# A change to a kernel

A Trainium2 kernel in raw Bass. Each change is traced through the code before it is run; then its result is given, and at the end why.

## The kernel

This version passes the check below. Parts that the changes do not touch are left out, as marked.

~~~python
import concourse.bass as bass
from concourse import mybir
from contextlib import ExitStack
import math
import numpy as np
F32 = mybir.dt.float32
I32 = mybir.dt.int32
F32R = mybir.dt.float32r
ALU = mybir.AluOpType
ACT = mybir.ActivationFunctionType
P = 128
EPS = 1e-5
# ... lines 13 to 15 left out
    def has(self, o):
        return not isinstance(self.base, int) or 0 <= 2 * self.base + self.j + o < self.items
    def reuses(self, o):
        return not isinstance(self.base, int) or 2 * self.base + self.j + o >= 2
    def item(self, o):
        return 2 * self.base + (self.j + o)
# ... lines 22 to 25 left out
def run_steps(eng, emit, items, ahead, after=0):
    for s in range(-ahead, 2):
        emit(Step(s // 2, s % 2, items))
    pairs = (items - ahead) // 2
    with eng.Fori(1, pairs) as i:
        emit(Step(i, 0, items))
        emit(Step(i, 1, items))
    for s in range(2 * pairs, items + after):
        emit(Step(s // 2, s % 2, items))
def attention(nc, x, wqkT, wvT, bqk, bv, phase, inv_wl, ident, x1):
    NB, S, D = x.shape
    TT, KT = S // P, D // P
# ... lines 38 to 42 left out
    with ExitStack() as ctx:
# ... lines 44 to 57 left out
        xin = [sb(f"xin{h}", [P, TT, D]) for h in range(2)]
# ... lines 59 to 83 left out
        xin_loaded = [sem(f"xin_loaded{h}") for h in range(2)]
# ... lines 85 to 101 left out
        def rows(t, b):
            return t[bass.ds(b, 1), :, :].rearrange("a (t p) d -> p (a t) d", p=P)
        block = ctx.enter_context(nc.Block())
        @block.sync
        def _(sp):
# ... lines 107 to 113 left out
            def emit(st):
                if st.has(3):
# ... lines 116 to 118 left out
                    sp.dma_start(xin[h][:, :, :], rows(x, st.item(3))).then_inc(xin_loaded[h], 16)
                if st.has(0):
# ... lines 121 to 123 left out
                    sp.dma_start(xres[h][:, :, :], rows(x, st.item(0))).then_inc(xres_loaded[h], 16)
                    for r in range(2):
                        sp.wait_ge(out_free[r], 2 * st.item(0) + 2)
                    sp.dma_start(rows(x1, st.item(0)), xout[h][:, :, :]).then_inc(stored[h], 16)
            run_steps(sp, emit, NB, 3)
            for h in range(2):
                sp.wait_ge(stored[h], 16 * (NB // 2))
        @block.gpsimd
        def _(pool):
            nc.gpsimd.memset(neg_half[:, :], -0.5).then_inc(consts_set, 1)
            pool.wait_ge(consts_set, 1)
            def emit(st):
# ... lines 136 to 140 left out
            run_steps(pool, emit, NB, 3)
        @block.vector
        def _(dve):
# ... lines 144 to 150 left out
            def emit(st):
# ... lines 152 to 188 left out
                if st.has(3):
                    h, n, b = st.half(3), st.turn(3), st.item(3)
                    dve.wait_ge(xin_loaded[h], 16 * (n + 1))
                    for t in range(TT):
                        nc.vector.bn_stats(stats[:, t, :], xin[h][:, t, :])
# ... lines 194 to 214 left out
                if st.has(3):
# ... lines 216 to 219 left out
                    for t in range(TT):
                        ins = nc.vector.tensor_scalar(xn[h][:, t, :], xin[h][:, t, :], mv[h][:, t, 0:1],
                                                      rstd[h][:, t:t + 1], ALU.subtract, ALU.mult)
                        ins.then_inc(xn_ready, 1)
            run_steps(dve, emit, NB, 3)
        @block.scalar
        def _(act):
            act.wait_ge(shift_set, 5)
            def emit(st):
# ... lines 229 to 255 left out
            run_steps(act, emit, NB, 3)
        @block.tensor
        def _(pe):
# ... lines 259 to 263 left out
            def emit(st):
# ... lines 265 to 314 left out
            run_steps(pe, emit, NB, 3)
def expert_ffn(nc, tag, x, weights, indices, experts, w1aT, w1b, w2aT, w2b, ident):
    D = x.shape[2]
# ... lines 318 to 322 left out
    NG, TT, KT = TOK // GRP, GRP // P, D // P
# ... lines 324 to 617 left out
def mamba(nc, x_in, out, w_in, conv_w, conv_b, norm_w, w_x, w_dt, b_dt, a_log, d_skip, w_out,
          pick_bc, sum_n, ident):
    NB, S, D = x_in.shape
# ... lines 621 to 625 left out
    TT, KT, CT = S // P, D // P, DI // P
# ... lines 627 to 645 left out
    with ExitStack() as ctx:
# ... lines 647 to 667 left out
        xin = sb("xin", [P, TT, D])
# ... lines 669 to 697 left out
        xin_loaded = sem("xin_loaded")
# ... lines 699 to 701 left out
        ms_done = sem("ms_done")
        rrms_done = sem("rrms_done")
        xl_ready = sem("xl_ready")
        res_ready = sem("res_ready")
        res_stored = sem("res_stored")
        xh_ready = sem("xh_ready")
        f_full = [sem(f"f_full{r}") for r in range(FB)]
        f_free = [sem(f"f_free{r}") for r in range(FB)]
        hT_ready = sem("hT_ready")
        u_tanh = sem("u_tanh")
        u_ready = sem("u_ready")
        z_tanh = sem("z_tanh")
        z_ready = sem("z_ready")
        xd_ready = sem("xd_ready")
        sp_in = sem("sp_in")
        sp_exp = sem("sp_exp")
        sp_ln = sem("sp_ln")
        sp_w = sem("sp_w")
        sp_steps = sem("sp_steps")
        du_ready = sem("du_ready")
        dt_ready = sem("dt_ready")
        bc_ready = sem("bc_ready")
        dt_spread = [sem(f"dt_spread{r}") for r in range(2)]
        du_spread = [sem(f"du_spread{r}") for r in range(2)]
        decay_ready = sem("decay_ready")
        drive_ready = sem("drive_ready")
        scanned = sem("scanned")
        weighed = sem("weighed")
        summed = sem("summed")
        y_read = sem("y_read")
        y_skip = sem("y_skip")
        gated = sem("gated")
        o_full = sem("o_full")
        o_read = sem("o_read")
        res_back = sem("res_back")
        stored = sem("stored")
        NW = 15
        def rows(t, b):
            return t[bass.ds(b, 1), :, :].rearrange("a (t p) d -> p (a t) d", p=P)
        def du_pair(h, i):
            return du_sb[1 + h if i else 0]
        def f_count(b, use):
            return F_PER[use % FB] * b + use // FB + 1
        def f_read(b, use):
            return len(range(use % FB, F_BC, FB)) * b + use // FB + 1
        def spread(b, q):
            return 16 * (BLK // 2 * b + q // 2 + 1)
        block = ctx.enter_context(nc.Block())
        @block.sync
        def _(sp):
            for dst, src in ((id_sb[:, :], ident), (win[:, :, :], w_in.rearrange("(k p) e -> p k e", p=P)),
                             (wx[:, :, :], w_x.rearrange("(k p) e -> p k e", p=P)),
                             (wdt[0:R, :], w_dt), (wout[:, :, :], w_out.rearrange("(k p) e -> p k e", p=P)),
                             (cw[:, :, :], conv_w), (cb[:, :], conv_b), (nw[:, :], norm_w), (bdt[:, :], b_dt),
                             (dsk[:, :], d_skip), (nega[:, :, :], a_log), (pick_s[:, :, :], pick_bc), (sum_q[:, :], sum_n)):
                sp.dma_start(dst, src).then_inc(w_loaded, 16)
            def spread_block(st, o, q):
                h, b = st.half(o), st.item(o)
                c, r = BLK * b + q, q % 2
                rows_q = slice(CH * (q % BPT), CH * (q % BPT) + CH)
                again = q >= 2 or st.has(o - 1)
                if q % (BLK // 2) == 0:
                    sp.wait_ge(dt_ready, 2 * b + q // (BLK // 2) + 1)
                if again:
                    sp.wait_ge(decay_ready, G * (c - 1))
                sp.dma_start(dt_rep[r][:, :], dt_sb[h][rows_q, q // BPT, :].unsqueeze(1).to_broadcast([CH, Q, S]))\
                    .then_inc(dt_spread[r], 16)
                if q % (BLK // 2) == 0:
                    sp.wait_ge(du_ready, 2 * b + q // (BLK // 2) + 1)
                if again:
                    sp.wait_ge(drive_ready, c - 1)
                sp.dma_start(du_rep[r][:, :],
                             du_pair(h, q // BPT // 2)[rows_q, q // BPT % 2, :].unsqueeze(1).to_broadcast([CH, Q, S]))\
                    .then_inc(du_spread[r], 16)
            def emit(st):
                if st.has(0) and not st.has(-1):
                    spread_block(st, 0, 0)
                    spread_block(st, 0, 1)
                for q in range(BLK):
                    if q < BLK - 2 and st.has(0):
# ... lines 782 to 804 stand in the diff
            nc.gpsimd.memset(neg_half[:, :], -0.5).then_inc(half_set, 1)
            pool.wait_ge(half_set, 1)
            def emit(st):
                for q in range(BLK):
                    if st.has(0):
                        h, b = st.half(0), st.item(0)
                        c = BLK * b + q
                        pool.wait_ge(scanned, c + 1)
                        if q == 0:
                            pool.wait_ge(bc_ready, 2 * G * (b + 1))
                        s = state[q % RING]
                        nc.gpsimd.tensor_tensor(s[:, :, :], s[:, :, :], bc_sb[h][:, G:2 * G, :],
                                                ALU.mult).then_inc(weighed, 1)
                    if st.has(1) and DT_AT + 1 <= q < DT_AT + 3:
                        h, b, i = st.half(1), st.item(1), q - DT_AT - 1
                        pair = slice(2 * i, 2 * i + 2)
                        pool.wait_ge(dt_ready, 2 * b + i + 1)
                        nc.gpsimd.tensor_tensor(du_pair(h, i)[:, :, :], dt_sb[h][:, pair, :], u_sb[h][:, pair, :],
                                                ALU.mult).then_inc(du_ready, 1)
                    if st.has(0) and q in (7, 11, 15):
                        h, c = st.half(0), (q - 7) // 4
# ... lines 826 to 841 stand in the diff
        @block.vector
        def _(dve):
            dve.wait_ge(w_loaded, 16 * 13)
            nc.vector.memset(wdt[R:RX, :], 0.0).then_inc(scaled, 1)
            nc.vector.memset(fr1[:, :, 0:PAD], 0.0).then_inc(scaled, 1)
            for r in range(2):
                nc.vector.memset(decay[r][:, :, 0:1], 0.0).then_inc(scaled, 1)
            nc.vector.tensor_scalar(cw[:, :, :], cw[:, :, :], 0.5, None, ALU.mult).then_inc(scaled, 1)
            nc.vector.tensor_scalar(cb[:, :], cb[:, :], 0.5, None, ALU.mult).then_inc(scaled, 1)
            nc.vector.tensor_scalar(win[:, :, DI:2 * DI], win[:, :, DI:2 * DI], 0.5, None,
                                    ALU.mult).then_inc(scaled, 1)
            dve.wait_ge(scaled, 5)
            for c in range(CT):
                for k in range(K):
                    nc.vector.tensor_scalar(tap[:, c, k, :], id_sb[:, :], cw[:, c, k:k + 1], None,
                                            ALU.mult).then_inc(scaled, 1)
            dve.wait_ge(a_ready, 1)
            nc.vector.tensor_scalar(nega[:, :, :], nega[:, :, :], -1.0, None, ALU.mult).then_inc(scaled, 1)
            def front(st, q):
                h, b = st.half(1), st.item(1)
                if 6 <= q < 6 + CT:
                    c = q - 6
                    r = c % 2
                    if c == 0 and st.reuses(1):
                        dve.wait_ge(o_full, 2 * (b - 1))
                    dve.wait_ge(u_tanh, CT * b + c + 1)
                    nc.vector.scalar_tensor_tensor(out=u_sb[h][:, c, :], in0=fr3[:, r, :], scalar=1.0,
                                                   in1=fr2[:, r, :], op0=ALU.add,
                                                   op1=ALU.mult).then_inc(u_ready, 1)
                for c in range(CT):
                    if Z_AT[c] + 1 == q:
                        use = F_Z[c]
                        dve.wait_ge(z_tanh, CT * b + c + 1)
                        nc.vector.scalar_tensor_tensor(out=z_sb[h][:, c, :], in0=z_sb[h][:, c, :], scalar=1.0,
                                                       in1=ps_f[use % FB][:, :], op0=ALU.add,
                                                       op1=ALU.mult).then_inc(f_free[use % FB], 1)
                if DT_AT + 1 <= q < DT_AT + 3:
                    i = q - DT_AT - 1
                    n = 2 * b + i
                    w = fr1[:, :, PAD:PAD + S]
                    dve.wait_ge(sp_w, n + 1)
                    nc.vector.scalar_tensor_tensor(out=w, in0=w, scalar=1.0, in1=fr2[:, :, :],
                                                   op0=ALU.subtract, op1=ALU.subtract).then_inc(sp_steps, 1)
                    dve.wait_ge(sp_steps, 2 * n + 1)
                    dve.wait_ge(sp_ln, n + 1)
                    nc.vector.tensor_tensor(w, fr3[:, :, :], w, ALU.subtract).then_inc(sp_steps, 1)
                    dve.wait_ge(sp_steps, 2 * n + 2)
                    nc.vector.scalar_tensor_tensor(out=dt_sb[h][:, 2 * i:2 * i + 2, :], in0=hT[:, :, :], scalar=0.0,
# ... lines 890 to 896 stand in the diff
                    dve.drain()
                    for t in range(TT):
                        ins = nc.vector.bn_aggr(mv[:, t, :], stats[:, t, :])
# ... lines 900 to 906 stand in the diff
                    nc.vector.tensor_tensor(ms_eps[:, :], ms_eps[:, :], mv[:, :, 1], ALU.mult).then_inc(ms_done, 1)
                    dve.wait_ge(ms_done, 3 * b + 2)
                    nc.vector.tensor_scalar(ms_eps[:, :], ms_eps[:, :], EPS, None, ALU.add).then_inc(ms_done, 1)
                    if st.has(1):
                        dve.wait_ge(f_full[1], f_count(b - 1, F_T + 1))
                    for t in range(TT):
                        ins = nc.vector.tensor_scalar(xl[:, t, :], xin[:, t, :], mv[:, t, 0:1], rstd[:, t:t + 1],
                                                      ALU.subtract, ALU.mult)
                    ins.then_inc(xl_ready, 1)
            def read_y(st, o, c):
                h, b = st.half(o), st.item(o)
                n = CT * b + c
                dve.wait_ge(summed, BLK // 2 * b + BPT // 2 * (c + 1))
                nc.vector.scalar_tensor_tensor(out=u_sb[h][:, c, :], in0=u_sb[h][:, c, :], scalar=dsk[:, c:c + 1],
                                               in1=ps_y[c % 2][:, :], op0=ALU.mult, op1=ALU.add).then_inc(y_read, 1)
                if c < CT - 1:
                    return
                dve.wait_ge(y_read, n + 1)
                nc.vector.tensor_tensor(u_sb[h][:, c, :], u_sb[h][:, c, :], z_sb[h][:, c, :],
                                        ALU.mult).then_inc(gated, 1)
            def emit(st):
                for q in range(BLK):
                    if st.has(0):
                        h, b = st.half(0), st.item(0)
                        c = BLK * b + q
                        s = state[q % RING]
                        dve.wait_ge(du_spread[q % 2], spread(b, q))
                        if q == 0:
                            dve.wait_ge(bc_ready, 2 * G * b + G)
                        if q >= RING or st.has(-1):
                            dve.wait_ge(summed, BLK // 2 * b + (q - RING) // 2 + 1)
                        nc.vector.tensor_tensor(s[:, :, :], du_rep[q % 2][:, :].unsqueeze(1).to_broadcast([P, G, S]),
                                                bc_sb[h][:, 0:G, :], ALU.mult).then_inc(drive_ready, 1)
                        dve.wait_ge(drive_ready, c + 1)
                        dve.wait_ge(decay_ready, G * (c + 1))
                        flat = s[:, :, :].rearrange("p g t -> p (g t)")
                        nc.vector.tensor_tensor_scan(flat, decay[q % 2][:, :, :].rearrange("p g t -> p (g t)"),
                                                     flat, 0.0, ALU.mult, ALU.add).then_inc(scanned, 1)
                    if q in (7, 11, 15) and st.has(0):
                        read_y(st, 0, (q - 7) // 4)
                    if q == 3 and st.has(-1):
                        read_y(st, -1, CT - 1)
                    if st.has(-1) and q in (5, 6):
                        b = st.item(-1)
                        v = q - 5
                        dve.wait_ge(res_back, 16 * (b + 1))
                        dve.wait_ge(o_full, 2 * b + v + 1)
                        nc.vector.tensor_tensor(x_new[:, 2 * v:2 * v + 2, :], x_new[:, 2 * v:2 * v + 2, :],
                                                ps_o[v][:, :].rearrange("p (t d) -> p t d", d=D),
                                                ALU.add).then_inc(o_read, 1)
                    if st.has(1):
                        front(st, q)
                    if st.has(2):
                        norm(st, q)
            run_steps(dve, emit, NB, 2, 1)
        @block.scalar
        def _(act):
            act.wait_ge(w_loaded, 16 * 13)
            nc.scalar.activation(nega[:, :, :], nega[:, :, :], ACT.Exp).then_inc(a_ready, 1)
            act.wait_ge(scaled, 8 + CT * K)
            def front(st, q):
                h, b = st.half(1), st.item(1)
                if q == 1:
                    for k in range(KT):
                        use = F_T + k
                        act.wait_ge(f_full[use % FB], f_count(b, use))
                        if k == 0 and st.has(0):
                            act.wait_ge(dt_ready, 2 * b)
                        nc.scalar.activation(hT[:, k, :], ps_f[use % FB][:, :], ACT.Copy,
                                             scale=nw[:, k:k + 1]).then_inc(f_free[use % FB], 1)
                if q in U_AT:
                    c = U_AT.index(q)
                    use = F_U[c]
                    act.wait_ge(f_full[use % FB], f_count(b, use))
                    nc.scalar.activation(fr1[:, c % 2, PAD:PAD + S], ps_f[use % FB][:, :],
                                         ACT.Copy).then_inc(f_free[use % FB], 1)
                if q in V_AT:
                    c = V_AT.index(q)
                    r = c % 2
                    use = F_V[c]
                    act.wait_ge(f_full[use % FB], f_count(b, use))
                    if c >= 2:
                        act.wait_ge(u_ready, CT * b + c - 1)
                    nc.scalar.activation(fr2[:, r, :], ps_f[use % FB][:, :], ACT.Identity,
                                         bias=cb[:, c:c + 1]).then_inc(f_free[use % FB], 1)
                    act.wait_ge(f_free[use % FB], f_read(b, use))
                    nc.scalar.activation(fr3[:, r, :], fr2[:, r, :], ACT.Tanh).then_inc(u_tanh, 1)
                for c in range(CT):
                    if Z_AT[c] == q:
                        use = F_Z[c]
                        act.wait_ge(f_full[use % FB], f_count(b, use))
                        if c == 0 and st.reuses(1):
                            act.wait_ge(gated, CT * (b - 1))
                        nc.scalar.activation(z_sb[h][:, c, :], ps_f[use % FB][:, :], ACT.Tanh).then_inc(z_tanh, 1)
                if q == X_AT:
                    use = F_X
                    act.wait_ge(f_full[use % FB], f_count(b, use))
                    if st.has(0):
                        act.wait_ge(bc_ready, 2 * G * b)
                    nc.scalar.activation(xd[:, :], ps_f[use % FB][0:RX, :], ACT.Copy).then_inc(f_free[use % FB], 1)
                if DT_AT <= q < DT_AT + 2:
                    i = q - DT_AT
                    n = 2 * b + i
                    for k in range(2):
                        c = 2 * i + k
                        use = F_DT + c
                        act.wait_ge(f_full[use % FB], f_count(b, use))
                        if i:
                            act.wait_ge(dt_ready, 2 * b + 1)
                        nc.scalar.activation(hT[:, k, :], ps_f[use % FB][:, :], ACT.Identity,
                                             bias=bdt[:, c:c + 1]).then_inc(f_free[use % FB], 1)
                    for k in range(2):
                        use = F_DT + 2 * i + k
                        act.wait_ge(f_free[use % FB], f_read(b, use))
                    nc.scalar.activation(fr2[:, :, :], hT[:, :, :], ACT.Abs).then_inc(sp_in, 1)
                    act.wait_ge(sp_in, n + 1)
                    nc.scalar.activation(fr2[:, :, :], fr2[:, :, :], ACT.Exp, scale=-1.0).then_inc(sp_exp, 1)
                    act.wait_ge(sp_exp, n + 1)
                    nc.scalar.activation(fr1[:, :, PAD:PAD + S], fr2[:, :, :], ACT.Identity,
                                         bias=1.0).then_inc(sp_w, 1)
                    nc.scalar.activation(fr3[:, :, :], fr2[:, :, :], ACT.Ln, bias=1.0).then_inc(sp_ln, 1)
                if q >= BC_AT:
                    for k in range(2):
                        g = 2 * (q - BC_AT) + k
                        use = F_BC + g
                        act.wait_ge(f_full[use % FB], f_count(b, use))
                        nc.scalar.activation(bc_sb[h][:, g, :], ps_f[use % FB][:, :], ACT.Copy).then_inc(bc_ready, 1)
            def decays(st, o, q):
                c = BLK * st.item(o) + q
                act.wait_ge(dt_spread[q % 2], spread(st.item(o), q))
                if q >= 2 or st.has(o - 1):
                    act.wait_ge(scanned, c - 1)
                for g in range(G):
                    nc.scalar.activation(decay[q % 2][:, g, 1:S], dt_rep[q % 2][:, 1:S], ACT.Exp,
                                         scale=nega[:, q, g:g + 1]).then_inc(decay_ready, 1)
            def emit(st):
                if st.has(0) and not st.has(-1):
                    decays(st, 0, 0)
                for q in range(BLK):
                    if q < BLK - 1 and st.has(0):
                        decays(st, 0, q + 1)
                    if q == BLK - 1 and st.has(1) and st.has(0):
# ... lines 1049 to 1055 stand in the diff
                        for t in range(TT):
                            nc.scalar.activation(xl[:, t, :], xl[:, t, :], ACT.Copy,
                                                 scale=rrms[:, t:t + 1]).then_inc(xh_ready, 1)
            run_steps(act, emit, NB, 2, 1)
        @block.tensor
        def _(pe):
            pe.wait_ge(w_loaded, 16 * 13)
            pe.wait_ge(scaled, 8 + CT * K)
            def take(st, use):
                b = st.item(1)
                if use >= FB:
                    if use - FB >= F_BC:
                        pe.wait_ge(bc_ready, 2 * G * b + use - FB - F_BC + 1)
                    else:
                        pe.wait_ge(f_free[use % FB], f_read(b, use - FB))
                elif st.has(0):
                    pe.wait_ge(bc_ready, 2 * G * b)
                return ps_f[use % FB]
            def project_in(st, use, e):
                f = take(st, use)
                for k in range(KT):
                    ins = nc.tensor.matmul(f[:, :], win[:, k, e * P:(e + 1) * P], hT[:, k, :],
                                           start=(k == 0), stop=(k == KT - 1))
                ins.then_inc(f_full[use % FB], 1)
            def front(st, q):
                h, b = st.half(1), st.item(1)
                if q == 1:
                    pe.wait_ge(xh_ready, TT * (b + 1))
                    for k in range(KT):
                        f = take(st, F_T + k)
                        for t in range(TT):
                            ins = nc.tensor.transpose(f[:, t * P:(t + 1) * P], xl[:, t, k * P:(k + 1) * P],
                                                      id_sb[:, :])
                        ins.then_inc(f_full[k % FB], 1)
                if q == U_AT[0]:
                    for k in range(KT):
                        pe.wait_ge(f_free[k], f_read(b, F_T + k))
                if q in U_AT:
                    c = U_AT.index(q)
                    project_in(st, F_U[c], c)
                if q in V_AT:
                    c = V_AT.index(q)
                    use = F_V[c]
                    f = take(st, use)
                    pe.wait_ge(f_free[F_U[c] % FB], f_read(b, F_U[c]))
                    for k in range(K):
                        ins = nc.tensor.matmul(f[:, :], tap[:, c, k, :], fr1[:, c % 2, k:k + S],
                                               start=(k == 0), stop=(k == K - 1))
                    ins.then_inc(f_full[use % FB], 1)
                for c in range(CT):
                    if Z_AT[c] == q:
                        project_in(st, F_Z[c], CT + c)
                if q == X_AT:
                    f = take(st, F_X)
                    pe.wait_ge(u_ready, CT * (b + 1))
                    for c in range(CT):
                        ins = nc.tensor.matmul(f[0:RX, :], wx[:, c, :], u_sb[h][:, c, :],
                                               start=(c == 0), stop=(c == CT - 1))
                    ins.then_inc(f_full[F_X % FB], 1)
                if DT_AT <= q < DT_AT + 2:
                    for c in (2 * (q - DT_AT), 2 * (q - DT_AT) + 1):
                        use = F_DT + c
                        f = take(st, use)
                        pe.wait_ge(f_free[F_X % FB], f_read(b, F_X))
                        nc.tensor.matmul(f[:, :], wdt[:, c * P:(c + 1) * P], xd[:, :], start=True,
                                         stop=True).then_inc(f_full[use % FB], 1)
                if q >= BC_AT:
                    for k in range(2):
                        g = 2 * (q - BC_AT) + k
                        use = F_BC + g
                        f = take(st, use)
                        nc.tensor.matmul(f[:, :], pick_s[:, g, :], xd[:, :], start=True,
                                         stop=True).then_inc(f_full[use % FB], 1)
            def sum_pair(st, o, q):
                b = st.item(o)
                tile = q // BPT
                if q % BPT == 0:
                    if tile >= 2:
                        pe.wait_ge(y_read, CT * b + tile - 1)
                    elif st.has(o - 1):
# ... lines 1136 to 1155 left out
            def emit(st):
# ... lines 1157 to 1165 left out
            run_steps(pe, emit, NB, 2, 1)
# ... lines 1167 to 1170 left out
def kernel(**inputs):
# ... lines 1172 to 1174 left out
    NB, S, D = x.shape
# ... lines 1176 to 1233 left out
~~~

## The check

Each version is built for the chip and then run in the instruction-level simulator with its race detector on. The run must end, and the outputs must be finite and agree with the reference within bounds. A version can fail by a data race, a semaphore race, a deadlock, NaN or inf, wrong values, a read of memory that it has not written, or a refusal by the build. The simulator fills memory that was never written with NaN and refuses most reads of bytes that still belong to an earlier tile.

## Change 1, to the kernel above

~~~diff
--- before.py
+++ after.py
@@ -782,23 +782,23 @@
                         spread_block(st, 0, q + 2)
                     if q >= BLK - 2 and st.has(1) and st.has(0):
                         spread_block(st, 1, q + 2 - BLK)
-                    if q == 0 and st.has(1):
-                        sp.wait_ge(res_ready, st.item(1) + 1)
-                        sp.dma_start(rows(out, st.item(1)), xin[:, :, :]).then_inc(res_stored, 16)
+                    if q == 10 and st.has(2):
+                        sp.wait_ge(res_ready, st.item(2) + 1)
+                        sp.dma_start(rows(out, st.item(2)), xin[:, :, :]).then_inc(res_stored, 16)
                     if q == 1 and st.has(-1):
                         b = st.item(-1)
                         sp.wait_ge(res_stored, 16 * (b + 1))
                         if st.has(-2):
                             sp.wait_ge(stored, 16 * b)
                         sp.dma_start(x_new[:, :, :], rows(out, b)).then_inc(res_back, 16)
-                    if q == 2 and st.has(2):
-                        if st.has(1):
-                            sp.wait_ge(res_stored, 16 * st.item(2))
-                        sp.dma_start(xin[:, :, :], rows(x_in, st.item(2))).then_inc(xin_loaded, 16)
+                    if q == 13 and st.has(3):
+                        if st.has(2):
+                            sp.wait_ge(res_stored, 16 * st.item(3))
+                        sp.dma_start(xin[:, :, :], rows(x_in, st.item(3))).then_inc(xin_loaded, 16)
                     if q == 9 and st.has(-1):
                         sp.wait_ge(o_read, 2 * (st.item(-1) + 1))
                         sp.dma_start(rows(out, st.item(-1)), x_new[:, :, :]).then_inc(stored, 16)
-            run_steps(sp, emit, NB, 2, 1)
+            run_steps(sp, emit, NB, 3, 1)
             sp.wait_ge(stored, 16 * NB)
         @block.gpsimd
         def _(pool):
@@ -826,16 +826,18 @@
                         pool.wait_ge(y_read, CT * st.item(0) + c + 1)
                         nc.gpsimd.tensor_tensor(u_sb[h][:, c, :], u_sb[h][:, c, :], z_sb[h][:, c, :],
                                                 ALU.mult).then_inc(gated, 1)
-                    if st.has(2) and q == 14:
+                    if st.has(2) and q == 8:
                         pool.wait_ge(xl_ready, st.item(2) + 1)
                         nc.gpsimd.tensor_tensor(xin[:, :, :], xin[:, :, :], xl[:, :, :],
                                                 ALU.add).then_inc(res_ready, 1)
-                    if st.has(2) and q == 12:
+                    if st.has(2) and q == 0:
                         pool.wait_ge(var_done, st.item(2) + 1)
                         nc.gpsimd.tensor_tensor(rstd[:, :], var_eps[:, :], neg_half[:, :],
                                                 ALU.pow).then_inc(rstd_done, 1)
-                    if st.has(2) and q == 13:
+                    if st.has(2) and q == 2:
                         pool.wait_ge(ms_done, 3 * (st.item(2) + 1))
+                        if st.has(1):
+                            pool.wait_ge(xh_ready, TT * st.item(2))
                         nc.gpsimd.tensor_tensor(rrms[:, :], ms_eps[:, :], neg_half[:, :],
                                                 ALU.pow).then_inc(rrms_done, 1)
             run_steps(pool, emit, NB, 2, 1)
@@ -890,7 +892,7 @@
                                                    in1=w, op0=ALU.max, op1=ALU.add).then_inc(dt_ready, 1)
             def norm(st, q):
                 b = st.item(2)
-                if q == 11:
+                if q == 0:
                     dve.wait_ge(xin_loaded, 16 * (b + 1))
                     for t in range(TT):
                         nc.vector.bn_stats(stats[:, t, :], xin[:, t, :])
@@ -900,7 +902,7 @@
                     ins.then_inc(mv_done, 1)
                     dve.wait_ge(mv_done, b + 1)
                     nc.vector.tensor_scalar(var_eps[:, :], mv[:, :, 1], EPS, None, ALU.add).then_inc(var_done, 1)
-                if q == 13:
+                if q == 2:
                     dve.wait_ge(rstd_done, b + 1)
                     nc.vector.tensor_tensor(ms_eps[:, :], rstd[:, :], rstd[:, :], ALU.mult).then_inc(ms_done, 1)
                     dve.wait_ge(ms_done, 3 * b + 1)
@@ -1049,7 +1051,7 @@
                         decays(st, 1, 0)
                     if st.has(1):
                         front(st, q)
-                    if st.has(2) and q == 15:
+                    if st.has(2) and q == 10:
                         b = st.item(2)
                         act.wait_ge(rrms_done, b + 1)
                         act.wait_ge(res_ready, b + 1)
~~~

### Trace

1. The hunks, in order.
 - SP: the residual store of `xin` to `out` moves from `q == 0`, item(1), to `q == 10`, item(2). It touches `res_ready` and `res_stored`.
 - SP: the load of `xin` moves from `q == 2`, item(2), to `q == 13`, item(3). It touches `xin_loaded` and `res_stored`.
 - SP: `run_steps(sp, emit, NB, 3, 1)`, so SP starts one step earlier.
 - Pool: the `xin += xl` add moves from q 14 to 8, `rstd` from 12 to 0 and `rrms` from 13 to 2. A wait `xh_ready, TT * st.item(2)` is added before `rrms`.
 - DVE: the statistics of `norm` move from q 11 to 0, and the normalisation from 13 to 2.
 - ACT: the scaling of `xl` by `rrms` moves from q 15 to 10.
 No shape, bank or buffer size changes.

2. Step ranges. SP statically emits s = -3..1, then the loop covers 2..2*pairs-1 with pairs = (NB-3)//2, then 2*pairs..NB. For NB = 8: pairs = 2, loop s = 2,3, tail 4..8. In the loop `has` is always true; the largest item is 3+3 = 6, in bounds. In general 2*pairs-1+3 <= NB-1. The other engines start at -2 with pairs = 3; each engine unrolls independently, so the numbers need not match. Would a small NB repeat steps (pairs = 0)? That needs NB <= 4; the shape is not printed, and attention uses the same form with `NB, 3`. Nothing printed points to a smaller batch here.

3. First trips of `xin`. At s = -3 only `q == 13 and st.has(3)` fires: item 0 is loaded, `has(2)` is false (item -1), so no wait. At s = -2, DVE q 0 waits `xin_loaded` 16. SP q 10 waits `res_ready` 1, stores item 0; q 13 waits `res_stored` 16, loads item 1. At s = -1, DVE waits 32. Middle, s = 3: SP stores item 5 after `res_ready` 6, waits `res_stored` 96, loads item 6. Last: s = NB-4 loads item NB-1, s = NB-3 stores it and loads nothing. Every load of `xin` follows the completed store of the previous item, which follows pool's add, which follows `xl_ready` and so DVE's reads. No overwrite is left unordered.

4. Can `res_stored` be met by different increments? The Trainium skill's DMA page warns that two DMAs in flight on one semaphore can mix partial counts. Each q 13 wait drains the previous store before the next is issued. Until s = NB-4 that leaves one in flight. There the wait is 16*(NB-1), and the only later store is item NB-1. The q 1 waits, 16*s, at s = NB-2 and NB-1 ask for 16*(NB-2) and 16*(NB-1), both already complete; s = NB asks 16*NB, the full count. `xin_loaded` is equally one at a time. The reload of `x_new` from `out` follows its residual store, and the final store follows `o_read`, so DRAM order holds.

5. `rstd`, `var_eps`, `mv`, `stats`. Pool at q 0 waits `var_done` b+1. DVE raises it after `dve.drain()`, so reads of the old `rstd` and `mv` by the previous item's `xl` instructions have finished. DVE at q 2 waits `rstd_done` b+1 before reading `rstd`, which also covers the next rewrite of `var_eps`. `mv_done` covers the aggregates and the old `stats`.

6. `ms_eps` and `rrms`. DVE rewrites `ms_eps` for b after `rstd_done` b+1; pool's read of `ms_eps` for b-1 stands earlier in pool's stream. The GPSIMD page warns that consecutive pool instructions are no barrier between cores. Is the read finished? Each core starts the next instruction only after its share of the former, and `rstd_done` needs all eight cores, so yes. `rrms` is read by ACT for b-1 with increments on `xh_ready`; the new wait, TT*b, covers all those reads. For s = -2, b = 0 there is no previous reader and `has(1)` is false.

7. `xl`. DVE writes item b at q 2 after `f_full[1]` reaches `f_count(b - 1, F_T + 1)`, PE's second transpose of item b-1. PE waits for `xh_ready` TT*b there, ACT waited for `res_ready` b, hence pool's read is done too. The page on TensorE says matmuls complete in program order, so the first transposes are finished. Pool adds at q 8 after `xl_ready`; ACT scales in place at q 10 after `res_ready` and `rrms_done`. PE's transposes at q 1 of the next step wait for all TT increments.

8. Does the now close f_full wait form a cycle? DVE q 2 of step s waits for PE q 1 of step s. That needs `xh_ready` from ACT q 10 of s-1 and `bc_ready` 2*G*b from ACT q 15 of s-1. ACT q 15 comes before anything that waits for DVE q 2 of s. PE sums standing before q 1 could need chunks 0 or 1, which DVE has scanned at q 0 and 1; pool weighs them after `var_done`, raised at DVE q 0. PE's `emit`, lines 1157 to 1165, is left out, so the place of the output projection is unseen. It needs `gated` from DVE q 3 and is consumed at DVE q 5 and 6; no printed line puts it ahead of q 1.

9. Other cycles. Pool q 0 waits for DVE's `norm` at q 0, which waits for SP's load at q 13 of s-1. SP before that issues spread 15, needing decays and drives through chunk 13 of s-1: all earlier. SP q 10 waits for pool q 8, having issued spreads through 12, so chunk 8 can finish. Pool q 2 waits for `ms_done`, raised before DVE's f_full wait. Pool q 8 needs chunk 8 scanned; that scan precedes DVE's front at q 8.

10. ACT q 10 waits for pool q 8. Could pool need a later ACT action? DVE must pass front(7), needing `u_tanh` for c = 0, 1, and reach the scan of chunk 8. ACT has by q 10 issued decays through 11. ACT's `decays` at q waits until chunk q-1 is scanned, before its front. A passing schedule in which DVE q 7 waits for V_AT[1] therefore has V_AT[1] <= 8. Its Z tanh stands at q-1 of DVE's use. So all needed ACT work precedes q 10. Pool's gate at q 7 takes `y_read` from DVE q 7, before that front.

11. Tail: at s = NB-3 the last `norm` runs, SP stores item NB-1 at q 10; later steps have no item(2). The counts of `res_ready`, `xh_ready`, `xin_loaded` end with NB items on both sides. Operands and engines are unchanged, so no new legality question arises.

12. Weighing: the riskiest new access is DVE's early write of `xl` at q 2 with PE's transposes just ahead. It is closed by `dve.wait_ge(f_full[1], f_count(b - 1, F_T + 1))`. The early `rrms` write is closed by the added `xh_ready` wait. Remaining doubt lies in PE's unseen order and NB. The forecast is a pass.

Verdict before the run: it passes the check (chance of passing: 86 in 100).

### Result

The version passed the check.

## Why change 1 passed

A near version failed with a data race:

~~~text
RaceCondition: Single-core race (core 0)
WRITE(m_rrms) without proper synchronization with prior op READ(m_rrms) which is Activation instruction #366, but this WRITE is only synchronized with Activation instructions through #365.
Prior Instruction I-5525 : ACT Activation wait:S[m_res_ready]>=1 out=[dt.float32@m_xl_set:[[1024, 128], [1, 256]]] in=[dt.float32@m_xl_set:[[1024, 128], [1, 256]], 0, dt.float32@m_rrms_set:[[4, 128], [1, 1]], 0] func=ActivationFunctionType.Copy  update:S[m_xh_ready]++1
[cut]
~~~

From that version to this one:

~~~diff
--- before.py
+++ after.py
@@ -837,4 +837,6 @@
                     if st.has(2) and q == 2:
                         pool.wait_ge(ms_done, 3 * (st.item(2) + 1))
+                        if st.has(1):
+                            pool.wait_ge(xh_ready, TT * st.item(2))
                         nc.gpsimd.tensor_tensor(rrms[:, :], ms_eps[:, :], neg_half[:, :],
                                                 ALU.pow).then_inc(rrms_done, 1)
~~~

The riskiest spot is `rrms`, one buffer that Pool now rewrites at `q == 2`. ACT reads it as `scale=rrms[:, t:t + 1]` at `q == 10` of the step before. The added `pool.wait_ge(xh_ready, TT * st.item(2))` keeps it right: every scaling increments `xh_ready`, so the value TT*b covers all reads for items 0 to b-1.

The near version lacks only that wait. Its message pairs a WRITE of `m_rrms` with ACT's read in #366, which waits `m_res_ready` >= 1, an item 0 scaling; the write was ordered only through #365.

By the code, the exposed write is item 1's at s = -1. `has(0)` is false there, so Pool has no `scanned` wait. `ms_done` leads back through `xin_loaded` and `res_stored` to Pool's own `res_ready`, never to ACT's scaling. From s = 0 on, chunk 0's `scanned` wait implies decays that ACT issues after the scaling.

In the passing kernel the write stood at q 13, and `ms_done` came from DVE's `norm` at q 13. DVE had by then waited for `u_tanh` of the same step, which ACT issues after the earlier scaling at q 15. Moving both to q 2 removed that cover.

The rule comes from the message: a write must be synchronised with the prior read.

On a chip. No chip run of this version is shown, and a pass in the simulator leaves that open.

The trace in hindsight. The forecast was right. Step 6 decided it: "The new wait, TT*b, covers all those reads." It did not note that only s = -1 depends on this wait.

Step 8 is false where "pool weighs them after `var_done`" speaks of chunks 0 and 1: at `q == 0` Pool's `weighed` instruction stands before the `var_done` wait, so only chunk 1 is weighed after it. The no-cycle finding survives.

Step 8 also rested on PE's left-out `emit`, and step 10 inferred `V_AT[1]` from the passing schedule. The pass settles, for the simulator, the doubts over PE's order and a small NB.

To carry over. When the write of a single buffer moves earlier in a software pipeline, check which wait ordered it after the last item's readers at the old place, and test the prologue step where the steady-state waits are absent.
